# A change to a kernel

A Trainium2 kernel in raw Bass. Each change is traced through the code before it is run; then its result is given, and at the end why.

## The inputs

The reference program's inputs, by name, type and shape:

~~~text
x: float32 [6250, 96]
src: int32 [100000]
dst: int32 [100000]
edge_attr_32: float32 [100000, 32]
edge_weight: float32 [100000]
L0_gnn_mW1: float32 [128, 96]
L0_gnn_mb1: float32 [96]
L0_gnn_mW2: float32 [96, 96]
L0_gnn_mb2: float32 [96]
L0_gnn_gW1: float32 [128, 96]
L0_gnn_gb1: float32 [96]
L0_gnn_gW2: float32 [96, 1]
L0_gnn_gb2: float32 [1]
L0_gnn_uW1: float32 [192, 96]
L0_gnn_ub1: float32 [96]
L0_gnn_uW2: float32 [96, 96]
L0_gnn_ub2: float32 [96]
L0_gnn_ln_g: float32 [96]
L0_gnn_ln_b: float32 [96]
L1_gnn_W: float32 [96, 96]
L1_gnn_b: float32 [96]
~~~

## The kernel

This version passes the check below. Parts that the changes do not touch are left out, as marked.

~~~python
import concourse.bass as bass
from concourse import mybir
from contextlib import ExitStack
P = 128
N, E = 6250, 100000
ND, ED = 96, 32
TG = 8
GE = TG * P
TURNS = -(-E // (2 * GE))
NG = 2 * TURNS
NT = NG * TG
NB = -(-N // P)
NP = NB * P
W = 80
NW = -(-NP // W)
AW = NP + 2 * W
VC = ND + 2
HC = 2 * ND
# ... lines 19 to 23 left out
REST = NT - -(-E // P)
WD = 12
# ... lines 26 to 42 stand in the diff
    parts = []
    for b in [0] + list(range(1, NB, 2)):
        n = 1 if b == 0 else 2
        needs = range(min(2 * (b + n - 1) + 3, NG))
# ... lines 47 to 52 stand in the diff
    ALU = mybir.AluOpType
    ACT = mybir.ActivationFunctionType
# ... lines 55 to 60 stand in the diff
            return ctx.enter_context(nc.sbuf_tensor(name, shape, dt))
        def sem(name):
            return ctx.enter_context(nc.semaphore(name))
        ident = sb("ident", [P, P])
# ... lines 65 to 81 stand in the diff
        gb2 = sb("gb2", [P, 1])
        half_gb2 = sb("half_gb2", [P, 1])
# ... lines 84 to 86 left out
        uw2 = sb("uw2", [ND + 1, ND])
        w_gcn = sb("w_gcn", [ND, ND])
# ... lines 89 to 101 stand in the diff
        dst_rel = sb("dst_rel", [P, NT])
# ... lines 103 to 109 stand in the diff
        acc1 = sb("acc1", [VC, AW])
        idx = sb("idx", [P, NT], i32)
        rows = [sb(f"rows{v}", [P, TG, ND]) for v in range(SLOTS)]
        edges_1 = sb("edges_1", [P, 2 * (GE + TG * HC + TG * VC)])
        HID0, VALS0 = 2 * GE, 2 * (GE + TG * HC)
# ... lines 115 to 122 stand in the diff
        prod = sb("prod", [P, TG, ND])
        lo8 = sb("lo8", [NG, TG])
        hi8 = sb("hi8", [NG, TG])
        lies = sb("lies", [NG, TG])
# ... lines 127 to 141 stand in the diff
        h = sb("h", [P, LAST, ND])
        h_g = sb("h_g", [P, LAST, ND])
# ... lines 144 to 157 left out
        ps_pair = [psum_pair("ps_xt"), psum_pair("ps_hid")]
# ... lines 159 to 162 left out
        ps_bt = psum("ps_bt")
        ps_bn = psum("ps_bn")
        places_ps = ps_fix[:, 0:HW]
# ... lines 166 to 186 left out
        s_feat = sem("s_feat")
        s_pre = sem("s_pre")
        s_gelu = sem("s_gelu")
# ... lines 190 to 192 left out
        s_win = sem("s_win")
# ... lines 194 to 209 left out
        s_win2 = [sem(f"s_win2{u}") for u in range(2)]
        s_acc2 = sem("s_acc2")
# ... lines 212 to 220 stand in the diff
        s_sum2 = sem("s_sum2")
        s_fin = sem("s_fin")
        s_finr = sem("s_finr")
        s_y = sem("s_y")
        s_out = sem("s_out")
        def at(eng, place):
            return place if isinstance(place, int) else eng.snap(place)
        def wait(eng, s, count):
            if not isinstance(count, int) or count > 0:
                eng.wait_ge(s, count)
        def run_pass(eng, step_fn, block_a=None, block_b=None, even=None, odd=None, ahead=False, end=None, close=None, finish=None, usual=None):
# ... lines 232 to 240 left out
            first = 1 if ahead else 0
# ... lines 242 to 273 left out
        edge_view = t["edge_t"].rearrange("f (g c) -> f g c", g=NG)
        x1s_view = x1s_table.rearrange("(b p) c -> p b c", p=P)
# ... lines 276 to 281 stand in the diff
               (gw2[:, :], t["gW2"]), (gb2[:, :], t["gb2"]),
               (mw2[0:ND, :], t["mW2"]), (mw2[ND:ND + 1, :], t["mb2"]),
               (uw1x[0:ND, :], t["uW1"][0:ND, :]), (uw1x[ND:ND + 1, :], t["ub1"]),
               (uw1a[:, :], t["uW1"][ND:HC, :]),
               (uw2[0:ND, :], t["uW2"]), (uw2[ND:ND + 1, :], t["ub2"]),
               (w_gcn[:, :], t["W"]), (ln_g[:, :], t["ln_g"]), (ln_b[:, :], t["ln_b"]),
# ... lines 288 to 292 left out
        def _(sp):
            sp.dma_start(idx[:, 0:IDX_FIRST], t["src_t"][:, 0:IDX_FIRST]).then_inc(s_idx[0], 16)
            sp.dma_start(dst_rows[:, :], t["dst_rows"]).then_inc(s_win_in, 16)
            sp.dma_start(feat[0][ND:P, :], edge_view[:, 0, :]).then_inc(s_edge[0], 16)
            for dst, src in WTS[:N_W1]:
                sp.dma_start(dst, src).then_inc(s_w1, 16)
            sp.dma_start(idx[:, IDX_FIRST:NT], t["src_t"][:, IDX_FIRST:NT]).then_inc(s_idx[1], 16)
            sp.dma_start(dst_i[:, :], t["dst_t"]).then_inc(s_dst, 16)
            sp.dma_start(weight[:, :], t["weight_t"]).then_inc(s_dst, 16)
            for dst, src in WTS[N_W1:]:
                sp.dma_start(dst, src).then_inc(s_wts, 16)
# ... lines 304 to 317 stand in the diff
                end1()
        @block.gpsimd
        def _(pool):
            def gathers(g, slot, table, rows_sem):
                last = g == NG - 1
                for k in range(TG - (REST if last else 0)):
                    nc.gpsimd.indirect_dma_start(
                        out=rows[slot][:, k, :], out_offset=None, in_=table,
                        in_offset=bass.IndirectOffsetOnAxis(ap=idx[:, TG * g + k:TG * g + k + 1], axis=0)).then_inc(
# ... lines 327 to 356 left out
            with pool.If(hard < 1):
                pool.wait_ge(s_xsw, 16 * NB)
                for i, g in enumerate(GATHERED):
                    if i >= SLOTS:
                        pool.wait_ge(s_acc2, PLACE[GATHERED[i - SLOTS]] + 1)
                    gathers(g, i % SLOTS, x1s_table, s_rows2)
            with pool.Else():
                pool.wait_ge(s_xsw, 16 * NB)
# ... lines 365 to 369 left out
        def _(pe):
            pe.wait_ge(s_const, N_CONST)
            pe.wait_ge(s_spread, 1)
            nc.tensor.matmul(ps_bn[:, 0:3 * NG + 1], ones[0:NG, :], spread[:, :], start=True, stop=True).then_inc(s_bcast, 1)
            pe.wait_ge(s_spread8, 1)
            nc.tensor.matmul(ps_bt[:, 0:DT], ones[0:NG, :], spread8[:, :], start=True, stop=True)
            nc.tensor.transpose(ps_bt[0:TW, DT:DT + NG], flat(node8[:, :, :]), ident[0:NG, 0:NG]).then_inc(s_bcast8, 1)
            def window(g, u, easy, lhs, rws, acc_sem, win_sem, far_hot_sem, far_win_sem):
                wait(pe, acc_sem, g)
                for k in range(TG):
                    mm = nc.tensor.matmul(ps_win[0:rws, 0:W], lhs[:, k, :], hot[u][:, k, :],
                                          start=(k == 0), stop=(k == TG - 1))
                mm.then_inc(win_sem, 1)
# ... lines 383 to 385 left out
                with pe.If(more > 0):
                    done = pe.value_load(steer[0:1, ds(2 * NG + g, 1)], min_val=0, max_val=NW * NG)
                    with pe.Fori(1, more + 1) as w:
                        pe.wait_ge(far_hot_sem, done + w)
                        for k in range(TG):
                            mm = nc.tensor.matmul(ps_win[0:rws, 0:W], lhs[:, k, :], far_hot[:, k, :],
                                                  start=(k == 0), stop=(k == TG - 1))
                        mm.then_inc(far_win_sem, 1)
# ... lines 394 to 396 left out
            def transposes(k, v):
                g = SLOTS * k + v
                pe.wait_ge(s_rows[v], group_rows(k, v))
                wait(pe, s_feat, g)
                for m in range(TG):
                    mm = nc.tensor.transpose(ps_xt[m // 4][0:ND, P * (m % 4):P * (m % 4 + 1)], rows[v][:, m, :], ident[:, :])
                mm.then_inc(s_xt, 1)
            def step1(k, v, easy, b):
                g, u = SLOTS * k + v, v % 2
                if isinstance(g, int) and g == 0:
# ... lines 407 to 414 stand in the diff
                        pe.wait_ge(s_edge[u], 16 * (SLOTS // 2 * k + v // 2 + 1))
                        pe.wait_ge(s_feat, g + 1)
                    wait(pe, s_gelu, 2 * g + half)
                    for j in range(2):
                        nc.tensor.matmul(ps_hid[j][:, 0:2 * HC], ones_b[:, :], flat(b1_split[:, :, :]), start=True, stop=False)
                        for q in range(2):
                            m = 4 * half + 2 * j + q
                            mm = nc.tensor.matmul(ps_hid[j][:, HC * q:HC * (q + 1)], feat[u][:, P * m:P * (m + 1)], w1[:, :],
                                                  start=False, stop=(q == 1))
# ... lines 424 to 429 stand in the diff
                            also()
                    if u == 0 and half == 0 and not (isinstance(g, int) and g == 0):
# ... lines 432 to 437 stand in the diff
                return 0, b
            def agg(b, n, added, copied):
                pe.wait_ge(s_acc, added)
# ... lines 441 to 444 left out
                wait(pe, s_xstc, copied)
                nc.tensor.matmul(ps_bt[0:ND, 0:P * n], mw2[:, :], acc1[0:ND + 1, ds(P * b, P * n)],
                                 start=True, stop=True).then_inc(s_agg, n)
            def upd_in(b, n, slot, read):
# ... lines 449 to 452 left out
                wait(pe, s_updr, read)
# ... lines 454 to 462 left out
            def block1a(b):
                agg(b, 1, NG, b - 1)
# ... lines 465 to 475 stand in the diff
                window1(NG - 2, 0, False)
                window1(NG - 1, 1, False)
            def end1():
                window1(NG - 2, 0, True)
                window1(NG - 1, 1, True)
                agg(NB - 2, 2, NG, NB - LAST - 1)
                upd_in(NB - 2, 2, *place(NB - 2))
# ... lines 483 to 486 left out
                pe.wait_ge(s_xstc, NB - LAST)
                pe.wait_ge(s_xs, NB)
                for m in range(LAST):
                    nc.tensor.transpose(ps_bt[0:ND, P * m:P * (m + 1)], x_nat[:, NB - LAST + m, :], ident[:, :]).then_inc(s_xst, 1)
            def block1b(b, easy=True):
                wait(pe, s_xstc, b)
                pe.wait_ge(s_xs, b + 1)
                nc.tensor.transpose(ps_bt[0:ND, 2 * P:3 * P], x_nat[:, b, :] if easy else xs[:, :], ident[:, :]).then_inc(s_xst, 1)
            run_pass(pe, step1, block1a, lambda b: block1b(b, False), ahead=True, even=LAG + 3, odd=LAG, end=end1, close=close1)
            def step2(k, v, easy, b):
# ... lines 497 to 499 left out
                window(g, u, easy, rows[v], ND, s_acc2, s_win2[u], s_far_hot2, s_far_win2)
            def block2(b, n=1):
                pe.wait_ge(s_sum2, b + n)
                wait(pe, s_finr, b)
# ... lines 504 to 526 stand in the diff
                                 start=True, stop=True).then_inc(s_win3, 1)
            def gathered_sums(i, n, col):
                pe.wait_ge(s_rows2[i % SLOTS], group_rows(i // SLOTS, i % SLOTS) - (16 * REST if i == len(GATHERED) - 1 else 0))
                pe.wait_ge(s_hot2, i + 1)
                if col == 0:
                    wait(pe, s_acc2, n)
                for k in range(TG):
# ... lines 534 to 555 stand in the diff
            def copy_rows(g, u):
                act.wait_ge(s_xt, g + 1)
                nc.scalar.activation(feat[u][0:ND, :].rearrange("p (m c) -> p m c", m=2), ps_pair[0][0:ND, :, :], ACT.Copy).then_inc(s_feat, 1)
            def step1(k, v, easy, b):
                g, u = SLOTS * k + v, v % 2
                if isinstance(g, int) and g == 0:
                    copy_rows(0, 0)
# ... lines 563 to 568 stand in the diff
                                         ps_pair[1][:, :, 0:2 * HC], ACT.Gelu).then_inc(s_gelu, 1)
# ... lines 570 to 573 left out
                        squash1(g - 1, 1 - u)
# ... lines 575 to 580 stand in the diff
                act.wait_ge(s_logit, g + 1)
                nc.scalar.activation(squash[u][:, :], logit[u][:, :], ACT.Tanh, bias=half_gb2[:, :], scale=0.5).then_inc(s_squash, 1)
            def copy_sums(b, n):
                wait(act, s_upd, b)
                act.wait_ge(s_agg, b + n)
                nc.scalar.activation(agg_t[:, 0:P * n], ps_bt[0:ND, 0:P * n], ACT.Copy).then_inc(s_aggc, n)
                nc.scalar.activation(wsum[ND:VC, 0:P * n], acc1[ND:VC, ds(P * b, P * n)], ACT.Copy).then_inc(s_wsum, n)
            def upd_gelu(b, n):
                act.wait_ge(s_upre, b + n)
                nc.scalar.activation(upd_t[0:ND, 0:P * n], ps_bt[0:ND, P * n:2 * P * n], ACT.Gelu).then_inc(s_ugelu, n)
# ... lines 591 to 599 stand in the diff
                squash1(NG - 1, 1)
                copy_sums(NB - 2, 2)
                upd_gelu(NB - 2, 2)
                for k in range(TG // 2):
                    cells2(0, k)
                block1b(NB - LAST - 1)
                for m in range(0, LAST, 2):
                    act.wait_ge(s_xs, NB - LAST + m + 1)
                    act.dma_start(x1s_view[:, NB - LAST + m, :], x_nat[:, NB - LAST + m, :]).then_inc(s_xsw, 16)
                act.wait_ge(s_xst, NB)
                nc.scalar.activation(acc1[0:ND, P * (NB - LAST):P * NB], ps_bt[0:ND, 0:P * LAST], ACT.Copy).then_inc(s_xstc, LAST)
            def block1b(b, easy=True):
                b = at(act, b)
                act.wait_ge(s_xs, b + 1)
                act.dma_start(x1s_view[:, ds(b, 1), :], x_nat[:, ds(b, 1), :] if easy else xs[:, :].rearrange("p (o c) -> p o c", o=1)).then_inc(s_xsw, 16)
                act.wait_ge(s_xst, b + 1)
                nc.scalar.activation(acc1[0:ND, ds(P * b, P)], ps_bt[0:ND, 2 * P:3 * P], ACT.Copy).then_inc(s_xstc, 1)
            run_pass(act, step1, block1a, lambda b: block1b(b, False), ahead=True, even=LAG + 3, odd=LAG, end=end1, close=close1)
            def step2(k, v, easy, b):
                pass
            def block2(b, added, n=1):
                act.wait_ge(s_acc2, added)
                wait(act, s_fin, b)
                nc.scalar.activation(agg_t[:, 0:P * n], acc1[0:ND, ds(P * b, P * n)], ACT.Copy).then_inc(s_sum2, n)
            def block2b(b):
# ... lines 625 to 647 stand in the diff
        def _(dve):
            nc.vector.memset(b1_split[:, :, :], 0.0)
            nc.vector.memset(rin[:, :], 1.0)
            nc.vector.memset(chosen[:, :], 0.0)
            nc.vector.memset(upd_t[ND:ND + 1, :], 1.0).then_inc(s_fill, 1)
            chain = [0]
            def link(ins):
# ... lines 655 to 663 stand in the diff
            link(nc.vector.tensor_reduce(hi8[:, :], tiles, AX, ALU.max))
            nc.vector.tensor_reduce(lo[:, :], lo8[:, :], AX, ALU.min)
            nc.vector.tensor_tensor(lies[:, :], hi8[:, :], lo8[:, :], ALU.subtract)
            link(nc.vector.tensor_reduce(hi[:, :], hi8[:, :], AX, ALU.max))
            nc.vector.tensor_scalar(lies[:, :], lies[:, :], float(WD - 1), None, ALU.is_gt)
            link(nc.vector.tensor_tensor(reach[:, :], hi[:, :], lo[:, :], ALU.subtract))
# ... lines 670 to 675 left out
            link(nc.vector.tensor_copy(win_off[:, :], win_i[:, :]))
            link(nc.vector.tensor_scalar(crossed[:, 1:NW], win_off[0:NG, 1:NW], reach[:, :], None, ALU.is_le))
            link(nc.vector.tensor_reduce(extra[:, :], crossed[:, 1:NW], AX, ALU.add))
            nc.vector.tensor_scalar(spread[:, 0:NG], ident[0:NG, 0:NG], lo[:, :], None, ALU.mult)
            nc.vector.tensor_scalar(spread[:, NG:2 * NG], ident[0:NG, 0:NG], extra[:, :], None, ALU.mult)
            link(nc.vector.scalar_tensor_tensor(spread[:, 3 * NG:3 * NG + 1], lo[:, :], due[0:NG, :], extra[:, :],
                                                ALU.is_lt, ALU.add))
# ... lines 683 to 692 stand in the diff
            dve.wait_ge(s_bcast, 1)
            nc.vector.tensor_copy(steer[0:1, :], ps_bn[0:1, 0:3 * NG + 1])
            link(nc.vector.tensor_copy(lo_all[:, :], ps_bn[:, 0:NG]))
            dve.wait_ge(s_dst, 32)
            link(nc.vector.tensor_tensor(dst_rel[:, :].rearrange("p (g k) -> p g k", k=TG),
                                         dst_i[:, :].rearrange("p (g k) -> p g k", k=TG),
                                         lo_all[:, :].rearrange("p (g o) -> p g o", o=1).to_broadcast([P, NG, TG]),
# ... lines 700 to 715 left out
            link(nc.vector.tensor_scalar(half_gb2[:, :], gb2[:, :], 0.5, None, ALU.mult))
# ... lines 717 to 719 left out
                return ap.rearrange("p (k o) -> p k o", o=1)
# ... lines 721 to 735 stand in the diff
            nc.vector.drain()
            nc.vector.tensor_scalar(cell[:, :, 1:2], cell[:, :, 0:1], float(-HW), None, ALU.add).then_inc(s_bcast8, 1)
            def over_window(ap):
                return ap.rearrange("p (k o) -> p k o", o=1).to_broadcast([P, TG, W])
            def one_hot(place, rel):
                return nc.vector.tensor_tensor(
                    place[:, :, :], over_window(rel),
# ... lines 743 to 749 left out
            def take_window(acc, rws, g, u, easy, win_sem, win_count, acc_sem, far_hot_sem, far_win_sem, weigh):
# ... lines 751 to 753 left out
                added = nc.vector.tensor_tensor(acc[0:rws, ds(first_node, W)], acc[0:rws, ds(first_node, W)],
                                                ps_win[0:rws, 0:W], ALU.add)
                if easy:
                    added.then_inc(acc_sem, 1)
                    return
                more = dve.value_load(steer[0:1, ds(NG + g, 1)], min_val=0, max_val=NW - 1)
                with dve.If(more > 0):
                    done = dve.value_load(steer[0:1, ds(2 * NG + g, 1)], min_val=0, max_val=NW * NG)
                    with dve.Fori(1, more + 1) as w:
# ... lines 763 to 766 left out
                        if weigh:
                            one_hot(far_hot, far_rel[:, :])
                            nc.vector.drain()
                            weigh_hot(far_hot, g, False).then_inc(far_hot_sem, 1)
                        else:
                            one_hot(far_hot, far_rel[:, :]).then_inc(far_hot_sem, 1)
# ... lines 773 to 794 left out
            def gate1(g, u):
# ... lines 796 to 799 left out
                nc.vector.tensor_tensor(vals[u][:, :, 0:ND], hid[u][:, :, 0:ND],
                                        column(gate_ps[u]).to_broadcast([P, TG, ND]), ALU.mult).then_inc(s_vals, 1)
            def step1(k, v, easy, b):
# ... lines 803 to 805 left out
                if not (isinstance(g, int) and g < 2):
                    window1(g - 2, u, easy)
                one_hot(hot[u], dst_rel[:, ds(TG * g, TG)])
                nc.vector.tensor_tensor(vals[u][:, :, ND + 1:VC], column(weight[:, ds(TG * g, TG)]),
                                        column(places_ps[:, 0:1]).to_broadcast([P, TG, 1]), ALU.add)
                if u == 1:
# ... lines 812 to 833 stand in the diff
                window1(NG - 1, 1, easy)
            def block1(firsts, seconds, easy=True):
# ... lines 836 to 866 left out
                for m, b in enumerate(seconds):
                    root_b = root[:, n_a + m:n_a + m + 1]
                    if not easy:
                        wait(dve, s_xst, b)
                        wait(dve, s_xsw, 16 * b)
                    nc.vector.tensor_scalar(row(x_nat, b) if easy else xs[:, :], h2_c[:, m, :], root_b, dinv[:, ds(b, 1)], ALU.mult,
                                            ALU.mult).then_inc(s_xs, 1)
# ... lines 874 to 891 left out
            dve.wait_ge(s_xstc, NB)
# ... lines 893 to 901 left out
            def node2(d):
                nc.vector.tensor_scalar(hot_node[:, :], places_ps[0:TW, 0:W], node_of[:, DENSE[d]:DENSE[d] + 1], None,
                                        ALU.is_equal).then_inc(s_hot_n, 1)
# ... lines 905 to 914 left out
            def usual2():
                dense2(0, 1)
                for q, turn in enumerate(TURNS2):
                    if q < NTURN:
                        node2(q)
                    for g in turn:
                        if g not in DENSE:
                            gathered2(GATHERED.index(g), g)
# ... lines 923 to 929 stand in the diff
                    nc.vector.drain()
                    for col, g in enumerate(turn):
                        if col:
                            nc.vector.drain()
                        else:
                            dve.wait_ge(s_win3, PLACE[turn[-1]] + 1)
# ... lines 936 to 941 left out
            def block2(blocks):
                n = len(blocks)
                nc.vector.drain()
                for m, b in enumerate(blocks):
                    if m == 0:
                        dve.wait_ge(s_fin, blocks[-1] + 1)
                    nc.vector.scalar_tensor_tensor(h[:, m, :], ps_bn[:, VC * m:VC * m + ND], dinv[:, ds(b, 1)],
                                                   x1b[:, ds(b, 1), :].rearrange("p o c -> p (o c)"),
                                                   ALU.mult, ALU.add).then_inc(s_finr, 1)
                nc.vector.drain()
                for m in range(n):
                    nc.vector.bn_stats(stats[:, m, :], h[:, m, :])
                nc.vector.drain()
                for m in range(n):
                    nc.vector.bn_aggr(mv[:, m, :], stats[:, m, :])
                nc.vector.drain()
                nc.vector.tensor_scalar(rin[:, 0:n].rearrange("p (k o) -> p k o", o=1), mv[:, 0:n, 1:2], EPS, None, ALU.add)
                rsqrt(n)
                wait(dve, s_out, 16 * blocks[0])
                for m in range(n):
                    nc.vector.tensor_scalar(y[:, m, :], h[:, m, :], mv[:, m, 0:1], root[:, m:m + 1], ALU.subtract,
                                            ALU.mult).then_inc(s_y, 1)
# ... lines 964 to 966 left out
def kernel(**inputs):
# ... lines 968 to 973 left out
    def by_tile(v, fill):
        full = np.full((EPAD,), fill, v.dtype)
        full[:E] = v
        return full.reshape(NT, P).T
# ... lines 978 to 1005 left out
~~~

## The check

Each version is built for the chip and then run in the instruction-level simulator with its race detector on. The run must end, and the outputs must be finite and agree with the reference within bounds. A version can fail by a data race, a semaphore race, a deadlock, NaN or inf, wrong values, a read of memory that it has not written, or a refusal by the build. The simulator fills memory that was never written with NaN and refuses most reads of bytes that still belong to an earlier tile.

## Change 1, to the kernel above

~~~diff
--- before.py
+++ after.py
@@ -26,17 +26,27 @@
 HH = -(-NB // 2)
 HW = HH * WD
 TW = TG * WD
-TURN = 3
-NTURN = NG // TURN
-MIXED = NTURN * TURN
-DENSE = list(range(0, MIXED, TURN))
+ROW = 12
+STARTS = (0, 3, 5, 8, 10)
+KINDS = "BPBPP"
+MIXED = NG // ROW * ROW
+DENSE = [g for g in range(MIXED) if g % ROW in STARTS]
+KIND = [KINDS[d % len(KINDS)] for d in range(len(DENSE))]
+NTURN = len(DENSE)
+BUILT = [d for d in range(NTURN) if KIND[d] == "B"]
+STORED = [d for d in range(NTURN) if KIND[d] == "P"]
 GATHERED = [g for g in range(NG) if g not in DENSE]
 DT = NTURN * TG
+PAIRS = len(STORED) * TG // 2
+PAIR_AT = 2
+CELLS = 2 * HW
+TURN_AFTER, PLACE_AFTER, SUMS_AFTER = 5, 11, 32
 WCH = 26
 EPS = 1e-5
 ROOT_SEED = float(0x5F3759DF)
 def second_pass():
-    turns = [[TURN * q + 1, TURN * q + 2, TURN * q] for q in range(NTURN)] + [list(range(MIXED, NG))]
+    ends = DENSE[1:] + [MIXED]
+    turns = [[g for g in range(d + 1, e)] + [d] for d, e in zip(DENSE, ends)] + [list(range(MIXED, NG))]
     order = [g for turn in turns for g in turn]
     place = {g: n for n, g in enumerate(order)}
     added = {g: q for q, turn in enumerate(turns) for g in turn}
@@ -47,6 +57,7 @@
         parts.append((b, n, max(added[g] for g in needs), max(place[g] for g in needs) + 1))
     return turns, place, parts
 TURNS2, PLACE, PARTS = second_pass()
+assert PAIR_AT + PAIRS == NG
 assert ND + ED == P and NB == TURNS and SLOTS % 2 == 0 and LEFT == 2
 def gnn_kernel(nc, t, out):
     fp32, i32, bf16 = mybir.dt.float32, mybir.dt.int32, mybir.dt.bfloat16
@@ -55,6 +66,7 @@
     AX = mybir.AxisListType.X
     ds = bass.ds
     x1s_table = nc.dram_tensor("x1s_table", [NP, ND], fp32, kind="Internal").ap()
+    b_table = nc.dram_tensor("b_table", [len(STORED) * P, TG * CELLS], fp32, kind="Internal").ap()
     ctx = ExitStack()
     with ctx:
         def sb(name, shape, dt=fp32):
@@ -65,17 +77,16 @@
         before = sb("before", [P, NG])
         ones = sb("ones", [P, P])
         ones_b = sb("ones_b", [P, P], bf16)
-        iota_i = sb("iota_i", [P, HW], i32)
+        shared = sb("shared", [P, TG * (CELLS + P)])
+        iota_i = shared[:, 2560:2560 + HW].bitcast(i32)
         win_i = sb("win_i", [P, NW], i32)
         win_off = sb("win_off", [P, NW])
         due_i = sb("due_i", [P, 1], i32)
         due = sb("due", [P, 1])
         pick_w = sb("pick_w", [P, 1])
         w1 = sb("w1", [P, HC])
-        b1 = sb("b1", [3, 2, HC])
-        b1_rest = sb("b1_rest", [3, 2, HC])
-        b1_part = sb("b1_part", [3, 2, HC])
-        b1_sum = sb("b1_sum", [3, 2, HC])
+        b1, b1_rest, b1_part, b1_sum = [shared[0:3, GE + 2 * HC * i:GE + 2 * HC * (i + 1)].rearrange("p (k c) -> p k c", k=2)
+                                        for i in range(4)]
         b1_hi = sb("b1_hi", [3, 2, HC], bf16)
         b1_split = sb("b1_split", [P, 2, HC], bf16)
         gw2 = sb("gw2", [P, ND])
@@ -89,13 +100,13 @@
         ln_g = sb("ln_g", [P, ND])
         ln_b = sb("ln_b", [P, ND])
         b_gcn = sb("b_gcn", [P, ND])
-        dst_rows = sb("dst_rows", [NG, GE], i32)
+        dst_rows = shared[0:NG, 0:GE].bitcast(i32)
         lo = sb("lo", [NG, 1])
         hi = sb("hi", [NG, 1])
         reach = sb("reach", [NG, 1])
         crossed = sb("crossed", [NG, NW])
         extra = sb("extra", [NG, 1])
-        spread = sb("spread", [NG, 3 * NG + 1])
+        spread = shared[0:NG, 2860:2860 + 3 * NG + 1]
         lo_all = sb("lo_all", [P, NG])
         steer = sb("steer", [1, 3 * NG + 1], i32)
         dst_i = sb("dst_i", [P, NT], i32)
@@ -103,7 +114,6 @@
         weight = sb("weight", [P, NT])
         wide = sb("wide", [P, NP])
         x_t = wide[0:ND + 1, :]
-        dense_b = wide[:, 0:TG * 2 * HW].rearrange("p (h c k j) -> p h c k j", h=2, k=TG, j=WD)
         x_nat = sb("x_nat", [P, NB, ND])
         x1b = sb("x1b", [P, NB, ND])
         dinv = sb("dinv", [P, NB])
@@ -115,8 +125,13 @@
         feat = [edges_1[:, GE * u:GE * (u + 1)] for u in range(2)]
         hid = [edges_1[:, HID0 + TG * HC * u:HID0 + TG * HC * (u + 1)].rearrange("p (k c) -> p k c", k=TG) for u in range(2)]
         vals = [edges_1[:, VALS0 + TG * VC * u:VALS0 + TG * VC * (u + 1)].rearrange("p (k c) -> p k c", k=TG) for u in range(2)]
-        hot_place = edges_1[:, 0:TG * 2 * HW].rearrange("p (k c) -> p k c", k=2 * TG)
-        hot_low = edges_1[:, TG * 2 * HW:TG * (2 * HW + P)].rearrange("p (k c) -> p k c", k=TG)
+        unit_b = [a[:, 0:TG * CELLS] for a in (wide, edges_1)]
+        hot_place = shared[:, 0:TG * CELLS].rearrange("p (k c) -> p k c", k=2 * TG)
+        hot_low = shared[:, TG * CELLS:TG * (CELLS + P)].rearrange("p (k c) -> p k c", k=TG)
+        PAIR = 2 * (CELLS + P)
+        pair_place = [shared[:, PAIR * i:PAIR * i + 2 * CELLS].rearrange("p (k c) -> p k c", k=4) for i in range(2)]
+        pair_low = [shared[:, PAIR * i + 2 * CELLS:PAIR * (i + 1)].rearrange("p (k c) -> p k c", k=2) for i in range(2)]
+        ready_b = [shared[:, 2 * PAIR + 2 * CELLS * i:2 * PAIR + 2 * CELLS * (i + 1)] for i in range(2)]
         hot = [sb(f"hot{u}", [P, TG, W]) for u in range(2)]
         logit = [sb(f"logit{u}", [P, TG]) for u in range(2)]
         squash = [sb(f"squash{u}", [P, TG]) for u in range(2)]
@@ -127,15 +142,16 @@
         over = sb("over", [NG, 1])
         chosen = sb("chosen", [NG, NG])
         is_dense = sb("is_dense", [NG, 1])
-        spread8 = sb("spread8", [NG, DT])
+        spread8 = shared[0:NG, 3160:3160 + DT]
         node8 = sb("node8", [NG, TG, WD])
         node_of = sb("node_of", [TW, NG])
         src_low = sb("src_low", [P, DT])
         cell = sb("cell", [P, DT, 2])
         sum_rows = sb("sum_rows", [TW, ND])
+        sum_cols = sb("sum_cols", [ND, TW])
         hot_node = sb("hot_node", [TW, W])
         far_rel = sb("far_rel", [P, TG])
-        far_hot = sb("far_hot", [P, TG, W])
+        far_hot = shared[:, 3500:3500 + TG * W].rearrange("p (k w) -> p k w", k=TG)
         agg_t = sb("agg_t", [ND, 2 * P])
         upd_t = sb("upd_t", [ND + 1, 2 * P])
         wsum = sb("wsum", [P, 2 * P])
@@ -212,9 +228,16 @@
         s_win3 = sem("s_win3")
         s_hot_d = sem("s_hot_d")
         s_hot_n = sem("s_hot_n")
+        s_pair_hot = sem("s_pair_hot")
+        s_pair_cells = sem("s_pair_cells")
+        s_pair_out = sem("s_pair_out")
+        s_stored = sem("s_stored")
+        s_loaded = sem("s_loaded")
         s_cells = sem("s_cells")
         s_cellc = sem("s_cellc")
         s_rowsum = sem("s_rowsum")
+        s_raw = sem("s_raw")
+        s_turned = sem("s_turned")
         s_rowsumc = sem("s_rowsumc")
         s_far_hot2 = sem("s_far_hot2")
         s_far_win2 = sem("s_far_win2")
@@ -276,6 +299,12 @@
         out_view = out.rearrange("(b p) c -> p b c", p=P)
         def flat(ap):
             return ap.rearrange("p a b -> p (a b)")
+        def stored_at(d):
+            return sum(kind == "P" for kind in KIND[0:d])
+        def pair_of(d, k):
+            return (stored_at(d) + k) % 2
+        def raw_sums(d):
+            return ps_pair[stored_at(d) % 2][0:ND, 0, 0:TW]
         WTS = [(w1[:, 0:ND], t["mW1"]), (w1[:, ND:HC], t["gW1"]),
                (b1[:, 0, 0:ND], t["mb1_3"]), (b1[:, 0, ND:HC], t["gb1_3"]),
                (b1[:, 1, 0:ND], t["mb1_3"]), (b1[:, 1, ND:HC], t["gb1_3"]),
@@ -304,14 +333,32 @@
             sp.dma_start(feat[1][ND:P, :], edge_view[:, 1, :]).then_inc(s_edge[1], 16)
             sp.dma_start(x_t[:, :], t["x_t"]).then_inc(s_nodes, 16)
             sp.dma_start(x_nat[:, :, :], t["x_nat"].rearrange("(b p) c -> p b c", p=P)).then_inc(s_nodes, 16)
+            def load(d):
+                if d < NTURN and KIND[d] == "P":
+                    p = STORED.index(d)
+                    sp.dma_start(unit_b[d % 2], b_table[P * p:P * (p + 1), :]).then_inc(s_loaded, 16)
+            def outputs(q):
+                for first, n, ready, _ in PARTS:
+                    if ready == q:
+                        for m in range(n):
+                            sp.wait_ge(s_y, first + m + 1)
+                            sp.dma_start(out_view[:, first + m, :], y[:, m, :]).then_inc(s_out, 16)
             def end1():
+                for n in range(PAIRS):
+                    p, v = n // (TG // 2), n % (TG // 2)
+                    sp.wait_ge(s_pair_out, 2 * n + 2)
+                    sp.dma_start(b_table[P * p:P * (p + 1), 2 * CELLS * v:2 * CELLS * (v + 1)], ready_b[n % 2]).then_inc(s_stored, 16)
+                sp.wait_ge(s_stored, 16 * PAIRS)
+                sp.wait_ge(s_win, NG)
+                load(1)
                 for m in range(1, LAST, 2):
                     sp.wait_ge(s_xs, NB - LAST + m + 1)
                     sp.dma_start(x1s_view[:, NB - LAST + m, :], x_nat[:, NB - LAST + m, :]).then_inc(s_xsw, 16)
-                for first, n, _, _ in PARTS:
-                    for m in range(n):
-                        sp.wait_ge(s_y, first + m + 1)
-                        sp.dma_start(out_view[:, first + m, :], y[:, m, :]).then_inc(s_out, 16)
+                for q in range(NTURN):
+                    sp.wait_ge(s_rowsum, q + 1)
+                    load(q + 2)
+                    outputs(q)
+                outputs(NTURN)
             sp.wait_ge(s_steer, 1)
             hard = sp.value_load(steer[0:1, 3 * NG:3 * NG + 1], min_val=0, max_val=NG * NW)
             with sp.If(hard < 1):
@@ -407,8 +454,13 @@
                     transposes(0, 0)
                 beside = spaced([] if b is None else [None, lambda: block1b(b)] if u == 0 else
                                 [lambda: agg(b, 1, 2 * b + 3, b - 2), None, lambda: upd_in(b, 1, *place(b)), lambda: upd_out(b, 1, place(b)[0])])
+                building = easy and g >= PAIR_AT
+                if building:
+                    pair_cells(g - PAIR_AT, 0, g)
                 for half in range(2):
                     if half == 0:
+                        if building and g > PAIR_AT:
+                            pe.wait_ge(s_pair_out, 2 * (g - PAIR_AT))
                         if isinstance(g, int) and g == 0:
                             pe.wait_ge(s_w1, W1_LANDED)
                             pe.wait_ge(s_bias, 1)
@@ -424,6 +476,8 @@
                     mm.then_inc(s_pre, 1)
                     late = isinstance(g, int) and g >= NG - 2
                     if half == late and not (isinstance(g, int) and g == NG - 1):
+                        if building:
+                            pe.wait_ge(s_pair_out, 2 * (g - PAIR_AT) + 1)
                         transposes(k + (v + 1) // SLOTS, (v + 1) % SLOTS)
                     for also in beside[2 * half:2 * half + 2]:
                         if also is not None:
@@ -432,6 +486,18 @@
                         window1(g - 2, 0, easy)
                 if u == 0 and not (isinstance(g, int) and g == 0):
                     window1(g - 1, 1, easy)
+                if building:
+                    pair_cells(g - PAIR_AT, 1, g)
+            def pair_cells(n, i, g):
+                if i == 0:
+                    pe.wait_ge(s_pair_hot, n + 1)
+                    pe.wait_ge(s_feat, g + 1)
+                else:
+                    pe.wait_ge(s_gelu, 2 * g + 2)
+                for m in range(2):
+                    mm = nc.tensor.matmul(ps_pair[i][:, m, 0:HW], pair_low[n % 2][:, i, :], pair_place[n % 2][:, 2 * i + m, :],
+                                          start=True, stop=True)
+                mm.then_inc(s_pair_cells, 1)
             def place(b):
                 if isinstance(b, int) and b > NB - LAST:
                     return b - (NB - LAST), NB - LAST
@@ -465,11 +531,12 @@
                 upd_in(b, 1, 0, b)
                 upd_out(b, 1, 0)
             def cells2(d, k):
+                n = TG * BUILT.index(d) + k
                 if k % (TG // 2) == 0:
-                    pe.wait_ge(s_hot_d, 2 * d + 2 * k // TG + 1)
-                wait(pe, s_cellc, TG * d + k - 1)
+                    pe.wait_ge(s_hot_d, 2 * n // TG + 1)
+                wait(pe, s_cellc, n - 1)
                 for m in range(2):
-                    mm = nc.tensor.matmul(ps_pair[k % 2][:, m, 0:HW], hot_low[:, k, :], hot_place[:, 2 * k + m, :],
+                    mm = nc.tensor.matmul(ps_pair[pair_of(d, k)][:, m, 0:HW], hot_low[:, k, :], hot_place[:, 2 * k + m, :],
                                           start=True, stop=True)
                 mm.then_inc(s_cells, 1)
             def close1():
@@ -504,23 +571,47 @@
                 for m in range(n):
                     nc.tensor.matmul(ps_bn[:, VC * m:VC * m + ND], agg_t[:, P * m:P * (m + 1)], w_gcn[:, :],
                                      start=True, stop=True).then_inc(s_fin, 1)
-            def dense2(d):
+            def dense_cells(d):
                 for k in range(TG // 2 if d == 0 else 0, TG):
                     cells2(d, k)
-                    if k == TG - 3:
-                        for b, n, ready, _ in PARTS:
-                            if ready == d - 1:
-                                block2(b, n)
-                if d == 0:
+                    if k == 0:
+                        turn_over(d - 1)
+                    if k == 1:
+                        place_sums(d - 1)
+                    if k == TG - 2:
+                        outputs(d - 1)
+            def outputs(q):
+                for b, n, ready, _ in PARTS:
+                    if ready == q:
+                        block2(b, n)
+            def dense_sums(d, chunks):
+                if d == 0 and chunks[0] == 0:
                     pe.wait_ge(s_xs, NB)
                     pe.wait_ge(s_xstc, NB)
-                wait(pe, s_rowsumc, d)
-                pe.wait_ge(s_cellc, TG * (d + 1))
-                for c in range(NB):
-                    mm = nc.tensor.matmul(ps_bt[0:TW, 0:ND], wide[:, TW * c:TW * (c + 1)],
-                                          x_nat[:, c, :], start=(c == 0), stop=(c == NB - 1))
-                mm.then_inc(s_rowsum, 1)
-            def place_sums(d, n, col):
+                if chunks[0] == 0:
+                    wait(pe, s_rowsumc, d - 1)
+                    if KIND[d] == "B":
+                        wait(pe, s_rowsumc, d)
+                        pe.wait_ge(s_cellc, TG * (BUILT.index(d) + 1))
+                    else:
+                        pe.wait_ge(s_loaded, 16 * (STORED.index(d) + 1))
+                for c in chunks:
+                    if KIND[d] == "B":
+                        mm = nc.tensor.matmul(ps_bt[0:TW, 0:ND], unit_b[d % 2][:, TW * c:TW * (c + 1)], x_nat[:, c, :],
+                                              start=(c == 0), stop=(c == NB - 1))
+                    else:
+                        mm = nc.tensor.matmul(raw_sums(d), x_nat[:, c, :],
+                                              unit_b[d % 2].rearrange("p (k x) -> p k x", k=TG)[:, :, WD * c:WD * (c + 1)],
+                                              start=(c == 0), stop=(c == NB - 1))
+                if chunks[-1] == NB - 1:
+                    mm.then_inc(s_rowsum, 1)
+            def turn_over(d):
+                if KIND[d] == "P":
+                    pe.wait_ge(s_raw, STORED.index(d) + 1)
+                    wait(pe, s_rowsumc, d)
+                    nc.tensor.transpose(ps_bt[0:TW, 0:ND], sum_cols[:, :], ident[0:ND, 0:ND]).then_inc(s_turned, 1)
+            def place_sums(d):
+                col = len(TURNS2[d]) - 1
                 pe.wait_ge(s_rowsumc, d + 1)
                 pe.wait_ge(s_hot_n, d + 1)
                 nc.tensor.matmul(ps_win[0:ND, W * col:W * (col + 1)], sum_rows[:, :], hot_node[:, :],
@@ -534,22 +625,31 @@
                     mm = nc.tensor.matmul(ps_win[0:ND, W * col:W * (col + 1)], rows[i % SLOTS][:, k, :], hot[i % 2][:, k, :],
                                           start=(k == 0), stop=(k == TG - 1))
                 mm.then_inc(s_win3, 1)
+            def gathered_of(turn):
+                for col, g in enumerate(turn):
+                    if g not in DENSE:
+                        gathered_sums(GATHERED.index(g), PLACE[g], col)
             def usual2():
                 for q, turn in enumerate(TURNS2):
-                    if q < NTURN:
-                        dense2(q)
+                    if q == NTURN:
+                        turn_over(q - 1)
+                        place_sums(q - 1)
+                        outputs(q - 1)
+                        gathered_of(turn)
+                    elif KIND[q] == "B":
+                        dense_cells(q)
+                        gathered_of(turn)
+                        dense_sums(q, range(0, NB))
                     else:
-                        for b, n, ready, _ in PARTS:
-                            if ready == q - 1:
-                                block2(b, n)
-                    for col, g in enumerate(turn):
-                        if g in DENSE:
-                            place_sums(q, PLACE[g], col)
-                        else:
-                            gathered_sums(GATHERED.index(g), PLACE[g], col)
-                for b, n, ready, _ in PARTS:
-                    if ready == NTURN:
-                        block2(b, n)
+                        dense_sums(q, range(0, TURN_AFTER))
+                        turn_over(q - 1)
+                        dense_sums(q, range(TURN_AFTER, PLACE_AFTER))
+                        place_sums(q - 1)
+                        dense_sums(q, range(PLACE_AFTER, SUMS_AFTER))
+                        gathered_of(turn)
+                        outputs(q - 1)
+                        dense_sums(q, range(SUMS_AFTER, NB))
+                outputs(NTURN)
             run_pass(pe, step2, block2, usual=usual2)
         @block.scalar
         def _(act):
@@ -563,6 +663,9 @@
                 wait(act, s_vals, g - 1)
                 beside = spaced([] if b is None else [None, lambda: block1b(b)] if u == 0 else
                                 [lambda: copy_sums(b, 1), None, lambda: upd_gelu(b, 1)])
+                building = easy and g >= PAIR_AT
+                if building:
+                    pair_copy(g - PAIR_AT, 0)
                 for half in range(2):
                     act.wait_ge(s_pre, 2 * g + half + 1)
                     nc.scalar.activation(flat(hid[u][:, 4 * half:4 * half + 4, :]).rearrange("p (j c) -> p j c", j=2),
@@ -575,6 +678,8 @@
                     for also in beside[2 * half:2 * half + 2]:
                         if also is not None:
                             also()
+                if building:
+                    pair_copy(g - PAIR_AT, 1)
                 if not (isinstance(g, int) and g >= NG - 2):
                     act.dma_start(feat[u][ND:P, :], edge_view[:, ds(g + 2, 1), :].rearrange("p o c -> p (o c)")).then_inc(s_edge[u], 16)
             def squash1(g, u):
@@ -591,9 +696,17 @@
             def block1a(b):
                 copy_sums(b, 1)
                 upd_gelu(b, 1)
+            def pair_copy(n, i):
+                act.wait_ge(s_pair_cells, 2 * n + i + 1)
+                if i == 0:
+                    wait(act, s_stored, 16 * (n - 1))
+                nc.scalar.activation(ready_b[n % 2][:, CELLS * i:CELLS * (i + 1)].rearrange("p (m x) -> p m x", m=2),
+                                     ps_pair[i][:, :, 0:HW], ACT.Copy).then_inc(s_pair_out, 1)
             def cells2(d, k):
-                act.wait_ge(s_cells, TG * d + k + 1)
-                nc.scalar.activation(dense_b[:, :, :, k, :], ps_pair[k % 2][:, :, 0:HW].rearrange("p h (c j) -> p h c j", j=WD), ACT.Copy).then_inc(s_cellc, 1)
+                act.wait_ge(s_cells, TG * BUILT.index(d) + k + 1)
+                nc.scalar.activation(unit_b[d % 2].rearrange("p (h c k j) -> p h c k j", h=2, k=TG, j=WD)[:, :, :, k, :],
+                                     ps_pair[pair_of(d, k)][:, :, 0:HW].rearrange("p h (c j) -> p h c j", j=WD),
+                                     ACT.Copy).then_inc(s_cellc, 1)
             def close1():
                 squash1(NG - 1, 1)
             def end1():
@@ -625,23 +738,41 @@
                 b = at(act, b)
                 act.wait_ge(s_y, b + 1)
                 act.dma_start(out_view[:, ds(b, 1), :], y[:, 0:1, :]).then_inc(s_out, 16)
+            def outputs(q):
+                for b, n, ready, added in PARTS:
+                    if ready == q:
+                        block2(b, added, n)
+            def rows_done(d):
+                if KIND[d] == "B":
+                    act.wait_ge(s_rowsum, d + 1)
+                else:
+                    act.wait_ge(s_turned, STORED.index(d) + 1)
+                wait(act, s_win3, PLACE[DENSE[d - 1]] + 1 if d else 0)
+                nc.scalar.activation(sum_rows[:, :], ps_bt[0:TW, 0:ND], ACT.Copy).then_inc(s_rowsumc, 1)
+            def turned(d):
+                if KIND[d] == "P":
+                    rows_done(d)
             def dense2(d):
-                wait(act, s_rowsum, d)
-                for k in range(TG // 2 if d == 0 else 0, TG):
-                    cells2(d, k)
-                    if k == 1:
-                        for b, n, ready, added in PARTS:
-                            if ready == d - 1:
-                                block2(b, added, n)
-                act.wait_ge(s_rowsum, d + 1)
-                wait(act, s_win3, TURN * d)
-                nc.scalar.activation(sum_rows[:, :], ps_bt[0:TW, 0:ND], ACT.Copy).then_inc(s_rowsumc, 1)
+                if KIND[d] == "B":
+                    wait(act, s_rowsum, d - 1)
+                    for k in range(TG // 2 if d == 0 else 0, TG):
+                        cells2(d, k)
+                        if k == 0:
+                            turned(d - 1)
+                        if k == 3:
+                            outputs(d - 1)
+                    rows_done(d)
+                else:
+                    turned(d - 1)
+                    outputs(d - 1)
+                    act.wait_ge(s_rowsum, d + 1)
+                    nc.scalar.activation(sum_cols[:, :], raw_sums(d), ACT.Copy).then_inc(s_raw, 1)
             def usual2():
                 for q in range(NTURN):
                     dense2(q)
-                for b, n, ready, added in PARTS:
-                    if ready >= NTURN - 1:
-                        block2(b, added, n)
+                turned(NTURN - 1)
+                outputs(NTURN - 1)
+                outputs(NTURN)
             run_pass(act, step2, lambda b: block2(b, NG), block2b, usual=usual2)
             act.wait_ge(s_out, 16 * NB)
         @block.vector
@@ -655,9 +786,10 @@
                 chain[0] += 1
                 ins.then_inc(s_chain, 1)
                 dve.wait_ge(s_chain, chain[0])
-            by_turn = lambda a: a[:, 0:MIXED].rearrange("p (x r) -> p x r", r=TURN)[:, :, 0:1]
             nc.vector.drain()
-            link(nc.vector.memset(by_turn(chosen), 1.0))
+            for r in STARTS:
+                start = nc.vector.memset(chosen[:, 0:MIXED].rearrange("p (x r) -> p x r", r=ROW)[:, :, r:r + 1], 1.0)
+            link(start)
             dve.wait_ge(s_win_in, 16)
             tiles = dst_rows[:, :].rearrange("g (k e) -> g k e", k=TG)
             nc.vector.tensor_reduce(lo8[:, :], tiles, AX, ALU.min)
@@ -683,10 +815,12 @@
             nc.vector.scalar_tensor_tensor(spread[:, 3 * NG:3 * NG + 1], over[:, :], is_dense[:, :], spread[:, 3 * NG:3 * NG + 1],
                                            ALU.mult, ALU.add)
             nc.vector.tensor_scalar(spread[:, 2 * NG:3 * NG], before[0:NG, :], extra[:, :], None, ALU.mult).then_inc(s_spread, 1)
-            own = lambda a: a[:, 0:MIXED].rearrange("p (x r) -> p x r", r=TURN)
-            nc.vector.tensor_tensor(spread8[:, :].rearrange("p (x k) -> p x k", k=TG),
-                                    own(ident[0:NG, 0:NG])[:, :, 0:1].to_broadcast([NG, NTURN, TG]),
-                                    lo8[:, :].rearrange("p (o k) -> p o k", o=1).to_broadcast([NG, NTURN, TG]), ALU.mult)
+            own = lambda a: a[:, 0:MIXED].rearrange("p (x r) -> p x r", r=ROW)
+            rows_of = NTURN // len(STARTS)
+            for m, r in enumerate(STARTS):
+                nc.vector.tensor_tensor(spread8[:, :].rearrange("p (x s k) -> p x s k", s=len(STARTS), k=TG)[:, :, m, :],
+                                        own(ident[0:NG, 0:NG])[:, :, r:r + 1].to_broadcast([NG, rows_of, TG]),
+                                        lo8[:, :].rearrange("p (o k) -> p o k", o=1).to_broadcast([NG, rows_of, TG]), ALU.mult)
             nc.vector.scalar_tensor_tensor(node8[:, :, :], lo8[:, :].rearrange("p (k o) -> p k o", o=1).to_broadcast([NG, TG, WD]),
                                            lo[:, :], places_ps[0:NG, 0:WD].rearrange("p (o w) -> p o w", o=1).to_broadcast([NG, TG, WD]),
                                            ALU.subtract, ALU.add).then_inc(s_spread8, 1)
@@ -721,15 +855,17 @@
             dve.wait_ge(s_idx[0], 16)
             dve.wait_ge(s_idx[1], 16)
             dve.wait_ge(s_bcast8, 1)
-            turns = lambda a: a[:, 0:TG * MIXED].rearrange("p (x r k) -> p x r k", r=TURN, k=TG)
-            by_tile = lambda a: a.rearrange("p (x k) -> p x k", k=TG)
+            turns = lambda a: a[:, 0:TG * MIXED].rearrange("p (x r k) -> p x r k", r=ROW, k=TG)
+            by_tile = lambda a: a.rearrange("p (x s k) -> p x s k", s=len(STARTS), k=TG)
             rel8 = flat(h[:, :, :])[:, 0:DT]
             high8 = flat(h_g[:, :, :])[:, 0:DT].bitcast(i32)
             low8 = flat(h2[:, :, :])[:, 0:DT].bitcast(i32)
             nc.vector.tensor_copy(node_of[:, :], ps_bt[0:TW, DT:DT + NG])
-            nc.vector.tensor_tensor(by_tile(rel8), turns(dst_i)[:, :, 0, :], by_tile(ps_bt[:, 0:DT]), ALU.subtract)
-            nc.vector.tensor_scalar(by_tile(high8), turns(idx)[:, :, 0, :], 7, None, ALU.logical_shift_right)
-            nc.vector.tensor_scalar(by_tile(low8), turns(idx)[:, :, 0, :], P - 1, None, ALU.bitwise_and)
+            for m, r in enumerate(STARTS):
+                nc.vector.tensor_tensor(by_tile(rel8)[:, :, m, :], turns(dst_i)[:, :, r, :], by_tile(ps_bt[:, 0:DT])[:, :, m, :],
+                                        ALU.subtract)
+                nc.vector.tensor_scalar(by_tile(high8)[:, :, m, :], turns(idx)[:, :, r, :], 7, None, ALU.logical_shift_right)
+                nc.vector.tensor_scalar(by_tile(low8)[:, :, m, :], turns(idx)[:, :, r, :], P - 1, None, ALU.bitwise_and)
             nc.vector.drain()
             nc.vector.tensor_copy(src_low[:, :], low8)
             nc.vector.scalar_tensor_tensor(cell[:, :, 0:1], column(high8), float(WD), column(rel8), ALU.mult, ALU.add)
@@ -812,22 +948,33 @@
                     gate1(g - 1, 0)
                 if b is not None and not (isinstance(b, int) and b == NB - LAST):
                     block1a(b)
+                if easy and PAIR_AT <= g + 1 < NG:
+                    pair_hot(g + 1 - PAIR_AT)
                 dve.wait_ge(s_gelu, 2 * g + 2)
                 nc.vector.tensor_tensor(prod[:, :, :], hid[u][:, :, ND:HC],
                                         gw2_ps.rearrange("p (o c) -> p o c", o=1).to_broadcast([P, TG, ND]), ALU.mult)
                 nc.vector.drain()
                 nc.vector.tensor_reduce(logit[u][:, :], prod[:, :, :], AX, ALU.add).then_inc(s_logit, 1)
+            def hots(d, ks, low, place):
+                g = DENSE[d]
+                for i, k in enumerate(ks):
+                    nc.vector.tensor_scalar(low[:, i, :], places_ps[:, 0:P], src_low[:, TG * d + k:TG * d + k + 1],
+                                            weight[:, TG * g + k:TG * g + k + 1], ALU.is_equal, ALU.mult)
+                shape = [P, 2 * len(ks), HW]
+                cells = cell[:, TG * d + ks[0]:TG * d + ks[-1] + 1, :].rearrange("p k (h o) -> p (k h) o", o=1)
+                return nc.vector.tensor_tensor(place, cells.to_broadcast(shape),
+                                               places_ps.rearrange("p (o w) -> p o w", o=1).to_broadcast(shape), ALU.is_equal)
+            def pair_hot(n):
+                v = n % (TG // 2)
+                wait(dve, s_pair_cells, 2 * (n - 1))
+                hots(STORED[n // (TG // 2)], [2 * v, 2 * v + 1], pair_low[n % 2], pair_place[n % 2]).then_inc(s_pair_hot, 1)
             def dense2(d, m):
-                g = DENSE[d]
                 ks = range(TG // 2 * m, TG // 2 * (m + 1))
-                wait(dve, s_cells, TG * (d - 1) + ks[-1] + 1)
-                for k in ks:
-                    nc.vector.tensor_scalar(hot_low[:, k, :], places_ps[:, 0:P], src_low[:, TG * d + k:TG * d + k + 1],
-                                            weight[:, TG * g + k:TG * g + k + 1], ALU.is_equal, ALU.mult)
-                cells = cell[:, TG * d + ks[0]:TG * d + ks[-1] + 1, :].rearrange("p k (h o) -> p (k h) o", o=1)
-                nc.vector.tensor_tensor(hot_place[:, 2 * ks[0]:2 * ks[-1] + 2, :], cells.to_broadcast([P, TG, HW]),
-                                        places_ps.rearrange("p (o w) -> p o w", o=1).to_broadcast([P, TG, HW]),
-                                        ALU.is_equal).then_inc(s_hot_d, 1)
+                i = BUILT.index(d)
+                if i == 0 and m == 0:
+                    dve.wait_ge(s_stored, 16 * PAIRS)
+                wait(dve, s_cells, TG * (i - 1) + ks[-1] + 1)
+                hots(d, ks, hot_low[:, ks[0]:ks[-1] + 1, :], hot_place[:, 2 * ks[0]:2 * ks[-1] + 2, :]).then_inc(s_hot_d, 1)
             def close1(easy=False):
                 gate1(NG - 1, 1)
                 window1(NG - 2, 0, easy)
@@ -923,7 +1070,7 @@
                     for b, n, ready, _ in PARTS:
                         if ready == q - 1:
                             block2(list(range(b, b + n)))
-                    if q + 1 < NTURN:
+                    if q + 1 < NTURN and KIND[q + 1] == "B":
                         for m in range(2):
                             dense2(q + 1, m)
                     nodes = [first_node(g) for g in turn]
~~~

### Trace

1. Hunks in order.
- Constants: groups of 12 with starts 0, 3, 5, 8, 10; units "B" (built) or "P" (stored).
- `b_table` in DRAM. `shared` in SBUF takes `iota_i`, the `b1*` tiles, `dst_rows`, `spread`, `spread8`, `far_hot`, the hot tiles and `ready_b`. `unit_b` is `wide`/`edges_1`. `sum_cols` is added.
- Semaphores `s_pair_hot`, `s_pair_cells`, `s_pair_out`, `s_stored`, `s_loaded`, `s_raw`, `s_turned`.
- SP: stores, loads, outputs per turn.
- PE: `pair_cells`, `cells2` banks, chunked sums, `turn_over`.
- ACT: `pair_copy`, `rows_done`, `turned`.
- DVE: strided setup by `STARTS`, `pair_hot`, `dense2` only for B.

2. Numbers. TURNS=49, NG=98, NT=784, NB=49, HW=300, TW=96. MIXED=96, NTURN=40, 24 stored, 16 built, PAIRS=96, and 2+96=98 meets the assert. DT=320, so `ps_bt[0:TW, DT:DT+NG]` ends at 418, inside 512 fp32.

3. `shared` is 5824 fp32 (23296 B). Setup tenants: `dst_rows` 0-1024, `b1*` 1024-2560, `iota_i` 2560-2860, `spread` 2860-3155, `spread8` 3160-3480, `far_hot` 3500-4140: disjoint. Net growth is 23296+384+768 minus about 16204, some 8.2 KB. SLOTS and several tiles are unseen, so no total is formed. Later tenants: pairs 0-2912, `ready_b` 2912-5312. `ready_b` meets `far_hot`, but `building` needs `easy` and the `far_hot` writes lie in the non-easy branch. `spread` and `spread8` are read by PE before `s_bcast`/`s_bcast8`, on which DVE waits before any `pair_hot`. The readers of `iota_i` and `b1` are left out.

4. Does pass 1 deadlock? At g=2, n=0: DVE issued `pair_hot(0)` at g=1, provided `easy` is true there; the lines of `run_pass` that decide it are left out. PE writes `ps_pair[0]` after `s_feat >= 3`. ACT copies it, `s_pair_out`=1, and PE's transposes wait for `2n+1`=1. `pair_cells(0,1)` waits for `s_gelu >= 6`; ACT's second copy gives 2, and PE at g=3 waits for 2 before writing `ps_hid`. At g=50, n=48, the waits are 96 and 97. At g=97 no transposes follow. `pair_hot(m)` waits for `2*(m-1)`, the finish of pair m-2, which used the same slot. On the printed lines the chain moves.

5. Is the stored layout right? Columns are 1200v + 600i + 300m + x, so k=2v+i and x'=300m+x. The reader takes `[:, :, WD*c:WD*(c+1)]`, which gives (k,j) for chunk c. The result [96,96] is transposed to [(k j), ND]. The values agree with the built path. The moving operand is [P,8,12] against a 2D output; 96 elements match, and the Trainium skill does not say how the builder compares shapes.

6. PSUM banks in pass 2. d=1 has raw sums in pair 0; d=2 starts its cells in pair (1+0)%2=1, and its k=1 cell in pair 0 follows `turn_over(1)`, which waits for `s_raw >= 1`. d=3 uses pair 1, d=4 pair 0; d=5 (stored_at 3) starts in pair 1, whose raw copy was awaited in `turn_over(3)`. d=1 writing pair 0 follows `s_cellc >= 8` from `dense_sums(0)`. Banks are covered. `ps_bt` is guarded by `wait(pe, s_rowsumc, d)`, in B sums and in `turn_over`.

7. `unit_b` reuse. `load(q + 2)` follows `s_rowsum >= q+1`, the last read of the same parity. ACT builds d after `s_rowsum >= d-1`. `load(1)` overwrites `feat` and `hid` after `s_win >= 98`, when their readers are done. `sum_cols` is rewritten only after `turned` of the stored unit before it waits for `s_turned`.

8. Pass 2 order. In a B turn PE does k=0, `turn_over`, k=1, `place_sums`, and ACT reaches `outputs` after k=3. PE's k=5 needs `s_cellc` at base+4, reached before ACT blocks; k=6 needs one more copy, which follows once DVE adds turn q-1. DVE's add needs only `place_sums(q-1)`. SP's `outputs(q)` needs stage q+1, whose load went out at iteration q-1. No cycle appears.

9. `s_stored`. Every store does `.then_inc(s_stored, 16)`. ACT at `pair_copy(n, 0)` waits for `16 * (n - 1)`, meant as "stores 0..n-2 have landed", before it rewrites `ready_b[n % 2]`. Which stores can be in flight then? SP issues store n-1 at `s_pair_out >= 2*(n-1)+2 = 2n`; ACT reached 2n at the end of the prior step. With n=2, the wait is 16; store 0 went out at `s_pair_out`=2, store 1 at 4, and nothing on SP waits for store 0 in between. Both may be running. Store 0 at 10 of 16 and store 1 at 6 make 16. The Trainium skill's DMA page says one queue's completions are not FIFO, that two DMAs in flight on one semaphore can pass the wait early, and asks for one semaphore per in-flight slot. Does another line order store 0? The only full wait is `sp.wait_ge(s_stored, 16 * PAIRS)`, after all stores. PE and DVE waits are on `s_pair_out` and `s_pair_cells`, never on a store. It stays open, for n=2 to 95.

10. `s_loaded` likewise. `load(3)` follows `s_rowsum >= 2`, `load(4)` follows `s_rowsum >= 3`, with no wait on `load(3)`. PE at d=3 waits for `16*2`=32. Load 1 gave 16, and the other 16 may mix loads 3 and 4. PE's d=2 is a built unit and waits for no load. The same holds for d=8 and 9. In d=1 only one load is outstanding, so that wait is sound. By contrast, `s_edge[u]`, `s_rows[v]` and the two `s_idx` are split per slot or part.

11. Weighing. Arithmetic, banks, aliases and progress hold on the printed lines. The flaw is that waits on `s_stored` and `s_loaded` can be met by increments of a later DMA; the overwrite of `ready_b` is the data race behind the first. The earliest is ACT's wait for 16 at n=2, in pass 1. It is a matter of schedule, so a checker that takes one queue's DMAs as ordered would let it through. `run_pass`'s ahead turn and the space total are smaller doubts. The likeliest failure is a semaphore race on `s_stored`.

Verdict before the run: it fails with a semaphore race (chance of passing: 45 in 100).

### Result

The version failed with a semaphore race.

~~~text
SemaphoreRace: Activation (I-18025) waits for semaphore $166 s_stored >= 16, which can be met by SP (I-93) (incremented it to 16) and also by SP (I-95) (incremented it to 32): on hardware the wait may pass after either.
~~~

## Trying a fix

Step 9 found it: Activation's wait at n=2 for `s_stored` >= 16 (I-18025) is met by SP's store 0 (I-93) or by increments from store 1 (I-95). A semaphore per `ready_b` slot is needed; step 10's `s_loaded` needs one per `unit_b` buffer.

~~~diff
--- before.py
+++ after.py
@@ -232,6 +232,6 @@
         s_pair_cells = sem("s_pair_cells")
         s_pair_out = sem("s_pair_out")
-        s_stored = sem("s_stored")
-        s_loaded = sem("s_loaded")
+        s_stored = [sem(f"s_stored{u}") for u in range(2)]
+        s_loaded = [sem(f"s_loaded{u}") for u in range(2)]
         s_cells = sem("s_cells")
         s_cellc = sem("s_cellc")
@@ -300,4 +300,6 @@
         def flat(ap):
             return ap.rearrange("p a b -> p (a b)")
+        def loads_to(d):
+            return sum(e % 2 == d % 2 for e in STORED if e <= d)
         def stored_at(d):
             return sum(kind == "P" for kind in KIND[0:d])
@@ -337,5 +339,5 @@
                 if d < NTURN and KIND[d] == "P":
                     p = STORED.index(d)
-                    sp.dma_start(unit_b[d % 2], b_table[P * p:P * (p + 1), :]).then_inc(s_loaded, 16)
+                    sp.dma_start(unit_b[d % 2], b_table[P * p:P * (p + 1), :]).then_inc(s_loaded[d % 2], 16)
             def outputs(q):
                 for first, n, ready, _ in PARTS:
@@ -348,6 +350,7 @@
                     p, v = n // (TG // 2), n % (TG // 2)
                     sp.wait_ge(s_pair_out, 2 * n + 2)
-                    sp.dma_start(b_table[P * p:P * (p + 1), 2 * CELLS * v:2 * CELLS * (v + 1)], ready_b[n % 2]).then_inc(s_stored, 16)
-                sp.wait_ge(s_stored, 16 * PAIRS)
+                    sp.dma_start(b_table[P * p:P * (p + 1), 2 * CELLS * v:2 * CELLS * (v + 1)], ready_b[n % 2]).then_inc(s_stored[n % 2], 16)
+                for u in range(2):
+                    sp.wait_ge(s_stored[u], 16 * (PAIRS // 2))
                 sp.wait_ge(s_win, NG)
                 load(1)
@@ -595,5 +598,5 @@
                         pe.wait_ge(s_cellc, TG * (BUILT.index(d) + 1))
                     else:
-                        pe.wait_ge(s_loaded, 16 * (STORED.index(d) + 1))
+                        pe.wait_ge(s_loaded[d % 2], 16 * loads_to(d))
                 for c in chunks:
                     if KIND[d] == "B":
@@ -700,5 +703,5 @@
                 act.wait_ge(s_pair_cells, 2 * n + i + 1)
                 if i == 0:
-                    wait(act, s_stored, 16 * (n - 1))
+                    wait(act, s_stored[n % 2], 16 * (n // 2))
                 nc.scalar.activation(ready_b[n % 2][:, CELLS * i:CELLS * (i + 1)].rearrange("p (m x) -> p m x", m=2),
                                      ps_pair[i][:, :, 0:HW], ACT.Copy).then_inc(s_pair_out, 1)
@@ -973,5 +976,6 @@
                 i = BUILT.index(d)
                 if i == 0 and m == 0:
-                    dve.wait_ge(s_stored, 16 * PAIRS)
+                    for u in range(2):
+                        dve.wait_ge(s_stored[u], 16 * (PAIRS // 2))
                 wait(dve, s_cells, TG * (i - 1) + ks[-1] + 1)
                 hots(d, ks, hot_low[:, ks[0]:ks[-1] + 1, :], hot_place[:, 2 * ks[0]:2 * ks[-1] + 2, :]).then_inc(s_hot_d, 1)
~~~

Store n now raises its slot's semaphore only after `s_pair_out` >= 2n+2, hence after the wait for store n-2. Load d follows `s_rowsum` >= d-1, hence PE's wait for the previous load into that buffer. The 96 stores split 48 and 48, so the full waits become 768 on each semaphore. Two more semaphores should fit. The remaining risk is a second fault in pass 2 or in a left-out reader of `shared`, hidden until now. Chance of passing: 77 in 100.

The patched version passed the check.

The pass confirms that the check finds no wait on the split semaphores that other increments than the counted ones can meet; the patched version was not run on a chip. The patch cures the fault and adds no wait between one store and the next: it costs two semaphores. The try calls a semaphore per slot needed, which is too strict: SP could instead wait for store n-1 in full before it issues store n, which would keep the two stores from being in flight together. The run does not show that the `s_loaded` hunks were needed, since the first version stopped at `s_stored` and no run tested them alone. The code supports them at d=3 and d=8.

## Why change 1 failed

The rule comes from the Trainium skill's DMA page: completions are not FIFO, and two DMAs in flight on one semaphore can satisfy a count wait early. When several DMAs raise one semaphore, an increment that a wait does not count is safe only when ordered after the wait or after the increments that it counted. That page reports stale data on trn2, so a chip is exposed too: ACT may overwrite `ready_b[0]` while store 0 still reads it. No run on a chip has shown this corruption in this kernel. Before the change there was no store to guard: ACT wrote `dense_b` straight into SBUF.

The trace in hindsight. Step 9 decided it, with the right wait, value and pair of stores.

False in step 9: "The only full wait is" SP's, and that PE and DVE waits are "never on a store". `dense2` has `dve.wait_ge(s_stored, 16 * PAIRS)`, 16 * 96 = 1536. It waits for all the stores before pass 2's hot tiles overwrite the `ready_b` columns of `shared`. It does not guard the rewrites of `ready_b` by `pair_copy` at n=2 to 95, so the conclusion of step 9 stands.

Step 10 is right for d=3 but overbroad in "The same holds for d=8 and 9". The wait at d=9 needs 96, all of loads 1, 3, 4, 6, 8 and 9, and `load(11)` is not yet out. The wait at d=8 for 80 is exposed, because `load(9)` may already be out.

The patched version touches neither the space total nor the moving shape of step 5, so the pass settles both for the check. Step 4's `run_pass` doubt rested on left-out lines, and the pass shows no deadlock in the run.

To carry over. When several DMAs raise one semaphore, check at each count wait whether a DMA that the wait does not count may already be issued. If one may, and its increments are not ordered after the counted ones, the count does not show which DMA has finished. Give each in-flight slot its own semaphore, or issue the later DMA only after the count wait or after a full wait for the earlier DMAs.
